# A change to a kernel

A Trainium2 kernel in raw Bass. Each change is traced through the code before it is run; then its result is given, and at the end why.

## The inputs

From the reference program:

~~~python
kernel_name = 'mk_cond_resid_d4_seqx_r2_8cd747'
~~~

The reference program's inputs, by name, type and shape:

~~~text
x: float32 [8, 512, 512]
cond_1024: float32 [8, 512]
mask_Bx1x1xS_ff0: float32 [8, 1, 1, 512]
L0_cond_w_W: float32 [1024, 1024]
L0_cond_w_b: float32 [1024]
L0_cond_wx_W: float32 [512, 512]
L0_cond_wx_b: float32 [512]
L0_cond_wh_W: float32 [512, 512]
L0_cond_wh_b: float32 [512]
L1_cond_Wx: float32 [512, 512]
L1_cond_Wh: float32 [512, 512]
L1_cond_b: float32 [512]
L2_cond_Wx: float32 [512, 512]
L2_cond_Wh: float32 [512, 512]
L2_cond_b: float32 [512]
L3_cond_c_attn_w: float32 [512, 1536]
L3_cond_c_attn_b: float32 [1536]
L3_cond_c_proj_w: float32 [512, 512]
L3_cond_c_proj_b: float32 [512]
L3_cond_uk_w: float32 [512, 512]
L3_cond_uk_b: float32 [512]
L3_cond_uv_w: float32 [512, 512]
L3_cond_uv_b: float32 [512]
~~~

## The kernel

This version passes the check below. Parts that the changes do not touch are left out, as marked.

~~~python
from contextlib import ExitStack
import concourse.bass as bass
from concourse import mybir
F32 = mybir.dt.float32
ALU = mybir.AluOpType
ACT = mybir.ActivationFunctionType
AX = mybir.AxisListType
P = 128
B, T, D = 8, 512, 512
KC = D // P
CH = 16
NCH = T // CH
N = CH * B
G0 = 3 * KC
XW = G0 + KC
SLOTS = 2
LAG12 = [CH + 2, 2 * (CH + 2)]
STEPS = T + LAG12[1]
HR = 2 * CH
XR = 4
TILES = [(b, tc) for tc in range(T // P) for b in range(B)]
# ... lines 22 to 48 left out
HG = 4
HPG = 4
HD = P // HPG
QC = T // P
PER = HG * QC
UNITS = B * PER
EXTRAS = 2
FAR = 32
# ... lines 57 to 60 left out
RING = 3
MASK_STEP = T + 20
EARLY_V = [(0, 0), (0, 1), (0, 2), (1, 1), (1, 2)]
def tail_plan():
    v = [("v", u, c, k) for u, c in EARLY_V for k in range(KC)]
    image = [[("turn", 0, 0), ("turn", 0, 1)], [("turn", 0, 2), ("turn", 0, 3)]]
    image += [[("k", o)] for o in range(KC)]
    image += [[("turn", 1, 0), ("turn", 1, 1)], [("turn", 1, 2), ("turn", 1, 3)]]
    image += [[("image", k)] for k in range(KC)]
    pieces = [[x] for x in v[:8]] + image + [[x] for x in v[8:]]
    plan = {}
    for n in range(T + 1, STEPS):
        plan[n] = pieces.pop(0) if pieces else []
        if n >= T + LAG12[0] and len(layers_of(n)) == 1 and pieces and pieces[0][0][0] != "k":
            plan[n] = plan[n] + (pieces.pop(0) if len(pieces) > STEPS - 1 - n else [])
# ... lines 76 to 81 stand in the diff
        out.append(out[-1] + per_step(n))
    return out
def ring_parts(first):
    slot = first % HR
    head = min(CH, HR - slot)
    return [(0, slot, head)] + ([(head, 0, CH - head)] if head < CH else [])
# ... lines 88 to 91 left out
def columns_of(rows, j):
    return rows.rearrange("p g (q j r) -> p j g q r", q=KC, j=KC)[:, j]
def scan(nc, mem, sems, a):
# ... lines 95 to 103 left out
    tiles = TILES
    last0, last1 = T - CH, T + 2
    def tail_of(n, kind):
        return [x for x in TAIL.get(n, []) if x[0] == kind]
# ... lines 108 to 113 left out
    with nc.Block(no_gpsimd_drain=True) as block:
        @block.sync
        def _(sp):
            def load_tile(i):
                b, tc = tiles[i]
                if i >= XR:
                    sp.wait_ge(s.x_turned, i - XR + 1)
                slot = (i + 1) % XR
                sp.dma_start(mem.xrows[:, slot, :], a["x"][b, tc * P:(tc + 1) * P, :]).then_inc(s.x_in[slot], 16)
            def load_layer(l):
                for dst, src in ((mem.wx[l], a[f"L{l}_Wx"]), (mem.wh12[:, l - 1, :, :], a[f"L{l}_Wh"])):
                    sp.dma_start(dst[:, :, :], src.rearrange("(k p) n -> p k n", p=P)).then_inc(s.layer_in[l - 1], 16)
            for i in range(PRELOADED, len(tiles)):
# ... lines 127 to 130 left out
            sp.wait_ge(s.layer_in[0], 32)
            sp.wait_ge(s.layer_in[1], 32)
            sp.wait_ge(s.x_turned, len(tiles))
            for q, src in enumerate((a["qkv_b"][2 * D:3 * D], a["proj_b"])):
                sp.dma_start(mem.bias_tiles[:, q, :], src.partition_broadcast(P)).then_inc(s.bias_in, 16)
            def load_weights(dst, src, ready):
                sp.dma_start(dst[:, :, :], src.rearrange("(k p) n -> p k n", p=P)).then_inc(ready, 16)
            sp.wait_ge(s.fill_done, nfill[last0])
            load_weights(mem.w_qkv, a["qkv_w"], s.qkv_in)
            sp.wait_ge(s.update_done, T)
# ... lines 141 to 147 stand in the diff
                         allow_slow_non_contiguous=True).then_inc(s.mask_in, 16)
            sp.wait_ge(s.image_made, 1)
            load_weights(mem.w_proj, a["proj_w"], s.proj_in)
            for ready in (s.qkv_in, *s.image_in_rows, s.image_bias_in, s.proj_in):
                sp.wait_ge(ready, 16)
            sp.wait_ge(s.bias_in, 32)
            sp.wait_ge(s.mask_in, 32)
        @block.tensor
        def _(pe):
            def main0(n):
# ... lines 158 to 160 left out
                for k in range(KC):
                    for j in range(KC):
                        mm = pe.matmul(mem.ps0[32 * j:32 * j + B, 0:2 * P],
                                       state[:, k, :], columns_of(mem.wh0[:, k, 0:3:2, :], j),
                                       start=(k == 0), stop=(k == KC - 1))
                mm.then_inc(s.reset_done, 1)
                for k in range(KC):
                    for j in range(KC):
                        mm = pe.matmul(mem.ps0o[32 * j:32 * j + B, 0:P],
                                       state[:, k, :], columns_of(mem.wh0[:, k, 1:2, :], j),
                                       start=(k == 0), stop=(k == KC - 1))
                mm.then_inc(s.update_done, 1)
            def main12(n):
# ... lines 174 to 181 left out
                for k in range(KC):
                    for j in range(KC):
                        mm = pe.matmul(mem.ps12[32 * j:32 * j + B * len(ls), P * l0:P * l1],
# ... lines 185 to 187 left out
                mm.then_inc(s.main12_done, 1)
            def fills(n):
                if n >= 2 and nfill[n - 1]:
                    pe.wait_ge(s.fill_kept, nfill[n - 1])
                for f, (layer, c, g) in enumerate(fills_of(n)):
# ... lines 193 to 197 left out
                    for k in range(KC):
                        rows = stage[layer - 1][:, c % 2, k, :] if layer else mem.first[:, k, :]
                        for j in range(KC):
                            at = g * P + 32 * j
                            mm = pe.matmul(mem.fillps[n % 2][32 * j:32 * (j + 1), f * N:(f + 1) * N],
                                           mem.wx[layer][:, k, at:at + 32], rows,
                                           start=(k == 0), stop=(k == KC - 1))
                    mm.then_inc(s.fill_done, 1)
            def turn_tile(i):
                slot = (i + 1) % XR
                if i < PRELOADED:
                    pe.wait_ge(s.x_early_in, 16 * PRELOADED)
                else:
                    pe.wait_ge(s.x_in[slot], 16 * ((i - PRELOADED) // XR + 1))
                if i >= 3:
                    pe.wait_ge(s.x_kept, i - 2)
                for k in range(KC):
                    mm = pe.transpose(mem.tile_ps[i % 3][:, k * P:(k + 1) * P],
                                      mem.xrows[:, slot, k * P:(k + 1) * P], mem.ident[:, :])
                mm.then_inc(s.x_turned, 1)
            def early_v(u, c, k):
# ... lines 219 to 225 left out
                mm = pe.matmul(mem.vps[q % 2][:, :], X[:, k, u, c * P:(c + 1) * P], mem.w_qkv[:, k, 2 * D:3 * D],
                               start=(k == 0), stop=(k == KC - 1))
                if k == KC - 1:
                    mm.then_inc(s.v_made, 1)
            def turn_image(w, k):
                q = KC * w + k
                pe.wait_ge(s.image_in_rows[w], 16)
                pe.wait_ge(s.x_kept, len(tiles))
                if q >= 2:
                    pe.wait_ge(s.turn_kept, q - 1)
                for o in range(KC):
                    mm = pe.transpose(mem.xps[q % 2][:, o * P:(o + 1) * P],
                                      mem.image_rows[w][:, o, k * P:(k + 1) * P], mem.ident[:, :])
                mm.then_inc(s.turned, 1)
            def image_k(o):
                pe.wait_ge(s.turn_kept, KC)
                for k in range(KC):
                    mm = pe.matmul(mem.kps[:, B * o:B * (o + 1)], mem.image_T[:, k, o * P:(o + 1) * P],
                                   mem.condT[:, k, :], start=(k == 0), stop=(k == KC - 1))
# ... lines 245 to 252 stand in the diff
                for kind, *what in TAIL.get(n, []):
                    if kind == "v":
                        early_v(*what)
                    elif kind == "turn":
                        turn_image(*what)
# ... lines 258 to 272 left out
        def _(act):
# ... lines 274 to 287 left out
            for n in range(STEPS + 1):
                if n and layers_of(n - 1):
                    tanh12(n - 1)
                for i in tiles_of(n - 1):
                    b, tc = tiles[i]
                    act.wait_ge(s.x_turned, i + 1)
# ... lines 294 to 303 left out
                for _, w, k in tail_of(n - 1, "turn"):
# ... lines 305 to 308 left out
                    nc.scalar.copy(mem.image_T[:, k, :], mem.xps[q % 2][:, :]).then_inc(s.turn_kept, 1)
        @block.vector
        def _(dve):
            def pre12(n):
# ... lines 313 to 320 left out
                if len(ls) == 2 and at[0] // CH % 2 == at[1] // CH % 2 and at[0] % CH == at[1] % CH:
                    nc.vector.tensor_tensor(mem.sum12[:, :, :, :], turned[:, :, :, 0:B],
                                            xw12[:, :, at[0] // CH % 2, :, at[0] % CH, :], ALU.add).then_inc(s.pre12, 1)
                    return
                for l in ls:
                    ins = nc.vector.tensor_tensor(mem.sum12[:, l, :, :], turned[:, l, :, 0:B],
                                                  xw12[:, l, at[l] // CH % 2, :, at[l] % CH, :], ALU.add)
                ins.then_inc(s.pre12, 1)
            def keep_fills(n):
                dve.wait_ge(s.fill_done, nfill[n + 1])
                for f, (layer, c, g) in enumerate(fills_of(n)):
                    if layer == 0:
                        at = g if g < 2 * KC else g + KC
                        dst = xw0[:, c % SLOTS, at, :, :]
                        bias = BIAS_AT["w_b"] + g if g < 2 * KC else BIAS_AT["wx_b"] + g - 2 * KC
                    else:
                        dst = xw12[:, layer - 1, c % 2, g, :, :]
                        bias = BIAS_AT[f"b{layer}"] + g
                    ins = nc.vector.tensor_scalar(
# ... lines 340 to 342 left out
            def chunk_sum(layer, c):
# ... lines 344 to 353 left out
                for at, length, states in parts:
                    rows = slice(at, at + length)
                    in_x = X[:, :, :, c * CH + at:c * CH + at + length]
                    if layer < 2:
                        dst = stage[layer][:, c % 2, :, :].rearrange("p k (t b) -> p k t b", b=B)[:, :, rows, :]
                        old = before[:, :, rows, :] if layer else in_x.rearrange("p k b t -> p k t b")
                        ins = nc.vector.tensor_tensor(dst, old, states, ALU.add)
                    else:
                        ins = nc.vector.tensor_tensor(in_x, before[:, :, rows, :].rearrange("p k t b -> p k b t"),
                                                      states.rearrange("p k t b -> p k b t"), ALU.add)
                ins.then_inc(s.chunk_sum, 1)
            def step0(n):
# ... lines 366 to 372 left out
                nc.vector.tensor_tensor(
                    three[:, 0:3:2, :, :],
                    mem.tp0[:, 0:2 * P].rearrange("p (g q c) -> p g q c", g=2, c=32)[:, :, :, 0:B],
                    inputs[:, 0:3:2, :, :], ALU.add).then_inc(s.pre0, 1)
# ... lines 377 to 379 left out
                nc.vector.tensor_tensor(
                    three[:, 1, :, :],
                    mem.tp0[:, 2 * P:3 * P].rearrange("p (q c) -> p q c", c=32)[:, :, 0:B],
                    inputs[:, 1, :, :], ALU.add).then_inc(s.pre0o, 1)
                dve.wait_ge(s.gates0, n + 1)
                nc.vector.tensor_tensor(mem.gated0[:, :, :], mem.gates0[:, 0:KC, :],
                                        mem.pre0[:, 2 * KC:G0, :], ALU.mult).then_inc(s.gated0, 1)
                dve.wait_ge(s.gated0, n + 1)
                nc.vector.tensor_tensor(mem.mem0[:, :, :], mem.gated0[:, :, :],
                                        xw0[:, us, G0:XW, t, :], ALU.add).then_inc(s.memory0, 1)
                dve.wait_ge(s.update0, n + 1)
                nc.vector.tensor_tensor(mem.held0[:, :, :], mem.gates0[:, KC:2 * KC, :],
                                        state, ALU.mult).then_inc(s.held0, 1)
                dve.wait_ge(s.tanh0, n + 1)
                nc.vector.scalar_tensor_tensor(out=mem.fresh0[:, :, :], in0=mem.gates0[:, KC:2 * KC, :],
                                               scalar=1.0, in1=mem.tanh0[:, :, :],
                                               op0=ALU.subtract, op1=ALU.mult).then_inc(s.fresh0, 1)
# ... lines 397 to 402 left out
            for n in range(STEPS + 1):
# ... lines 404 to 415 left out
                for _, u, c, k in tail_of(n - 1, "v"):
                    if k == KC - 1:
# ... lines 418 to 420 left out
                        nc.vector.tensor_tensor(mem.v[:, u, c, :], mem.vps[q % 2][:, :], mem.bias_tiles[:, 0, :],
                                                ALU.add).then_inc(s.v_kept, 1)
                for _, o in tail_of(n - 1, "k"):
                    if o == KC - 1:
                        dve.wait_ge(s.image_k_made, KC)
                        col = BIAS_AT["uk_b"]
# ... lines 427 to 437 stand in the diff
                    nc.vector.memset(mem.neg_later[:, :, QC - 1:QC], HIGHEST)
                    for qc in range(QC - 1):
                        nc.vector.memset(mem.addends[:, TRI[qc]:TRI[qc] + 1], 0.0)
                    masked(nc, mem, s, dve, 0)
                    dve.wait_ge(s.drop_made, 1)
                if MASK_STEP < n <= MASK_STEP + QC:
                    ins = addends(nc, mem, n - MASK_STEP - 1)
                    if n == MASK_STEP + QC:
                        ins.then_inc(s.mask_used, 1)
                if n == MASK_STEP + QC + 1:
                    hidden_extreme(nc, mem, s, dve, 0)
        @block.gpsimd
        def _(pool):
            nc.gpsimd.memset(mem.k_image[:, :, :, :], 0.0).then_inc(s.image_zero, 1)
            nc.gpsimd.memset(mem.drop[:, :], -HIGHEST).then_inc(s.zeroed, 1)
# ... lines 453 to 481 stand in the diff
                    pool.wait_ge(s.head_made, 1)
            pool.wait_ge(s.image_k_kept, 1)
            pool.wait_ge(s.image_zero, 1)
            for g in range(HPG):
                rows = slice(HD * g, HD * (g + 1))
                nc.gpsimd.tensor_copy(mem.k_image[rows, :, :, g], mem.k_column[rows, :, :].rearrange("p h b -> p b h"))
def setup(nc, mem, sems, a):
# ... lines 489 to 491 left out
    loads = [(mem.wx[0][:, :, 0:D], rows_of(a["w_W"][0:D, 0:D])),
             (mem.wx[0][:, :, D:2 * D], rows_of(a["w_W"][0:D, D:2 * D])),
             (mem.wx[0][:, :, 2 * D:3 * D], rows_of(a["wx_W"]))]
    state_loads = [(mem.wh0[:, :, 0:2, :].rearrange("p k g c -> p k (g c)"), rows_of(a["w_W"][D:2 * D, :])),
                   (mem.wh0[:, :, 2, :], rows_of(a["wh_W"]))]
    names = {"w_b": "w_b", "wh_b": "wh_b", "wx_b": "wx_b", "b1": "L1_b", "b2": "L2_b",
             "qkv_b": "qkv_b", "proj_b": "proj_b", "uk_b": "uk_b", "uv_b": "uv_b"}
    with nc.Block(no_gpsimd_drain=True) as block:
        @block.sync
        def _(sp):
            for b in range(B):
                sp.dma_start(mem.xrows[CH * b:CH * (b + 1), 0, :], a["x"][b, 0:CH, :]).then_inc(s.first_in, 16)
            sp.dma_start(mem.cond_rows[0:B, :], a["cond"]).then_inc(s.small_in, 16)
# ... lines 505 to 508 left out
            sp.wait_ge(s.inputs_in[2], 16)
            for i in range(PRELOADED):
                b, tc = TILES[i]
                sp.dma_start(mem.xrows[:, i + 1, :], a["x"][b, tc * P:(tc + 1) * P, :]).then_inc(s.x_early_in, 16)
        @block.scalar
        def _(act):
            for q, (dst, src) in enumerate(loads):
                act.dma_start(dst, src).then_inc(s.inputs_in[q], 16)
            for dst, src in state_loads:
                act.dma_start(dst, src).then_inc(s.weights_in, 16)
            act.wait_ge(s.x_turned, 1)
            nc.scalar.copy(mem.first[:, :, :].rearrange("p k (t b) -> p k b t", b=B),
                           mem.xps[0][:, :].rearrange("p (k b t) -> p k b t", k=KC, b=B)).then_inc(s.copied, 1)
            act.wait_ge(s.weights_in, 16 * len(state_loads))
        @block.gpsimd
        def _(pool):
            nc.gpsimd.memset(mem.ident[:, :], 0.0).then_inc(s.ident, 1)
            pool.wait_ge(s.ident, 1)
            nc.gpsimd.affine_select(out=mem.ident[:, :], in_=mem.ident[:, :], compare_op=ALU.not_equal,
                                    fill=1.0, base=0, pattern=[[-1, P]],
                                    channel_multiplier=1).then_inc(s.ident, 1)
            nc.gpsimd.memset(mem.xw0[:, :, G0 - KC:G0, :, :], 0.0).then_inc(s.zeroed, 1)
        @block.tensor
        def _(pe):
            pe.wait_ge(s.ident, 2)
            pe.wait_ge(s.first_in, 16 * B)
            for k in range(KC):
                mm = pe.transpose(mem.xps[0][:, k * P:(k + 1) * P], mem.xrows[:, 0, k * P:(k + 1) * P], mem.ident[:, :])
            mm.then_inc(s.x_turned, 1)
# ... lines 538 to 545 left out
            for g in range(G0):
# ... lines 547 to 549 left out
                for k in range(KC):
                    for j in range(KC):
                        at = g * P + 32 * j
                        mm = pe.matmul(mem.fillps[g % 2][32 * j:32 * (j + 1), 0:N], mem.wx[0][:, k, at:at + 32],
                                       mem.first[:, k, :], start=(k == 0), stop=(k == KC - 1))
                mm.then_inc(s.fill_done, 1)
        @block.vector
        def _(dve):
# ... lines 558 to 573 left out
            for g in range(G0):
# ... lines 575 to 577 left out
                nc.vector.tensor_scalar(mem.xw0[:, 0, at, :, :],
                                        mem.fillps[g % 2][:, 0:N].rearrange("p (t b) -> p t b", b=B),
                                        mem.biasT[:, bias:bias + 1], None, ALU.add).then_inc(s.fill_kept, 1)
# ... lines 581 to 605 left out
def masked(nc, mem, s, dve, u):
# ... lines 607 to 609 left out
    nc.vector.tensor_scalar(mem.neg_far[:, :], mem.mask_all[:, :], -1.0, -MASK_OUT,
                            ALU.mult, ALU.add).then_inc(s.mask_made, 1)
    nc.vector.tensor_scalar(mem.far_col[:, :], mem.mask_col[:, :], -1.0, -MASK_OUT, ALU.mult, ALU.add)
    dve.wait_ge(s.mask_made, 2 * u + 1)
    for qc in range(QC - 1):
        ins = nc.vector.tensor_reduce(mem.neg_later[:, u % 2, qc:qc + 1], mem.neg_far[:, (qc + 1) * P:T], AX.X, ALU.min)
    ins.then_inc(s.mask_made, 1)
    dve.wait_ge(s.mask_made, 2 * u + 2)
    nc.vector.tensor_scalar(mem.later_max[:, u % 2, :], mem.neg_later[:, u % 2, :], -1.0, None,
                            ALU.mult).then_inc(s.masked_ready, 1)
# ... lines 620 to 634 left out
def attention(nc, mem, sems, a, out):
# ... lines 636 to 643 left out
    def image_of(i):
        return i // QC + 1 if i % QC == 0 and i // QC + 1 < B * HG else None
    def probs_blocks(i):
        u, hg, qc = unit(i)
        return [(g, k) for g in range(HPG) for k in range(qc + 1)]
    def keys_of(qc):
        return slice(0 if qc < QC - 1 else 1, 1 + P * (qc + 1))
    def image_scores(group):
        return mem.image_scores[:, group % 2, :]
    with nc.Block(no_gpsimd_drain=True) as block:
        @block.sync
        def _(sp):
            def load_mask(u):
                if u:
                    sp.wait_ge(s.mask_used, u)
# ... lines 659 to 665 stand in the diff
                for tc in range(QC):
                    if u + 1 < B:
                        sp.wait_ge(s.product_kept, place[u, "proj", tc] + 1)
                    else:
# ... lines 670 to 675 stand in the diff
            def product(u, kind, c):
                n = place[u, kind, c]
                if n:
                    pe.wait_ge(s.product_kept, n)
# ... lines 680 to 689 stand in the diff
                                       mem.w_qkv[:, k, 2 * D:3 * D], start=(k == 0), stop=(k == KC - 1))
                elif kind == "proj":
                    pe.wait_ge(s.weighed_kept, HG * (u + 1))
                    mm = project(bank, u, c, range(HG))
                elif kind == "rows":
                    for k in range(KC):
                        mm = pe.transpose(bank[:, k * P:(k + 1) * P], mem.X[:, k, u, c * P:(c + 1) * P], mem.ident[:, :])
                else:
                    at = (0 if kind == "q" else D) + c * P
                    for k in range(KC):
                        mm = pe.matmul(bank[:, :], mem.w_qkv[:, k, at:at + P], mem.X[:, k, u, :],
                                       start=(k == 0), stop=(k == KC - 1))
                mm.then_inc(s.product_done, 1)
            def project(bank, u, tc, groups):
                for k in groups:
                    mm = pe.matmul(bank[:, :], mem.attnT[u % 2][:, k, tc * P:(tc + 1) * P],
                                   mem.w_proj[:, k, :], start=(k == 0), stop=(k == HG - 1), skip_group_check=True)
                return mm
            def scores(i):
# ... lines 709 to 712 left out
                for g in range(HPG):
                    if i:
                        pe.wait_ge(s.scores_read, HPG * (i - 1) + g + 1)
                    rows = slice(HD * g, HD * (g + 1))
                    pe.matmul(mem.banks[g][:, 0:keys.stop - keys.start], mem.qT[rows, hg % 2, qc * P:(qc + 1) * P],
                              mem.kT[rows, hg % 2, keys], start=True, stop=True).then_inc(s.scores_done, 1)
# ... lines 719 to 723 left out
            def turn(v, first, last):
                u, hg, qc = unit(v)
                blocks = probs_blocks(v)
                for r in range(qc + 2)[first:last]:
# ... lines 728 to 730 left out
                    bank = mem.banks[4 + q % 2]
                    if r <= qc:
                        if r == 0:
                            pe.wait_ge(s.exps_done, HPG * (v + 1))
                        for x, (g, k) in enumerate(blocks[HPG * r:HPG * (r + 1)]):
                            mm = pe.transpose(bank[:, x * P:(x + 1) * P],
                                              mem.probs[qc][:, g, 1 + k * P:1 + (k + 1) * P], mem.ident[:, :])
                    else:
                        pe.wait_ge(s.sums_ready, v + 1)
                        pe.wait_ge(s.extras_in, v + 1)
                        pe.transpose(bank[:, P:2 * P], mem.shares[:, v % RING, :], mem.ident[:, :])
                        mm = pe.transpose(bank[0:EXTRAS * HPG, 0:P], mem.extras[:, v % RING, :], mem.ident[:, :])
                        if image_of(v) is not None:
                            mm = image_products(bank, 2 * P, image_of(v))
                    mm.then_inc(s.turned, 1)
            def weigh(v):
                u, hg, qc = unit(v)
                pe.wait_ge(s.turn_kept, ended[v + 1])
# ... lines 749 to 754 stand in the diff
                for g in range(HPG):
                    at = HD * (HPG * hg + g)
                    pe.matmul(mem.banks[7][HD * g:HD * (g + 1), cols], mem.v_extra[:, u % 2, at:at + HD],
                              mem.probs_extra[:, qc, :], start=True, stop=False, skip_group_check=True)
                for kc in range(qc + 1):
                    for g in range(HPG):
                        at = HD * (HPG * hg + g)
                        x = g * (qc + 1) + kc
                        mm = pe.matmul(mem.banks[7][HD * g:HD * (g + 1), cols], mem.v[:, u % 2, kc, at:at + HD],
                                       mem.probsT[v % 2][:, x * P:(x + 1) * P], start=False, stop=(kc == qc),
                                       skip_group_check=True)
                mm.then_inc(s.weighed, 1)
            product(0, "k", 0)
            product(0, "q", 0)
            image_products(mem.banks[4], 0, 0).then_inc(s.image_made, 1)
            pe.wait_ge(s.image_kept, 1)
            for i in range(UNITS + 3):
# ... lines 772 to 783 left out
                if i >= UNITS and i < UNITS + 2:
                    pe.wait_ge(s.scores_read, HPG * UNITS)
                    for tc in (0, 1) if i == UNITS else (2, 3):
                        project(mem.banks[tc], B - 1, tc, range(HG - 1))
# ... lines 788 to 793 left out
            pe.wait_ge(s.weighed_kept, HG * B)
            for tc in range(QC):
                project(mem.banks[tc], B - 1, tc, [HG - 1]).then_inc(s.projected, 1)
        @block.scalar
        def _(act):
            def exps(i):
                u, hg, qc = unit(i)
                slot = i % RING
# ... lines 802 to 808 stand in the diff
                    nc.scalar.activation(row, row, ACT.Exp, bias=mem.neg_max[:, slot, g:g + 1], scale=-1.0,
                                         accum_out=mem.sums[:, slot, g:g + 1]).then_inc(s.exps_done, 1)
            def keep_turn(v, first, last):
                u, hg, qc = unit(v)
                n = HPG * (qc + 1)
                if first == 0 and v >= 2:
                    act.wait_ge(s.weighed, v - 1)
                for r in range(qc + 2)[first:last]:
                    q = ended[v] + r
                    act.wait_ge(s.turned, q + 1)
                    bank = mem.banks[4 + q % 2]
                    if r <= qc:
                        nc.scalar.copy(mem.probsT[v % 2][:, HPG * r * P:HPG * (r + 1) * P],
                                       bank[:, :]).then_inc(s.turn_kept, 1)
                    else:
                        if qc == 0 and v >= 2 * QC:
                            act.wait_ge(s.weighed_kept, v // QC - 1)
                        rows = slice(FAR * qc, FAR * qc + EXTRAS * HPG)
                        nc.scalar.copy(mem.probs_extra[rows, qc, :], bank[0:EXTRAS * HPG, 0:P])
                        if image_of(v) is not None:
                            nc.scalar.copy(image_scores(image_of(v)),
                                           bank[:, 2 * P:2 * P + HPG]).then_inc(s.image_kept, 1)
                        nc.scalar.copy(mem.shareT[:, v // QC % 2, qc * P:(qc + 1) * P],
                                       bank[:, P:2 * P]).then_inc(s.turn_kept, 1)
            def hidden_exps(u):
# ... lines 834 to 839 left out
                for qc in range(QC - 1):
                    ins = nc.scalar.activation(mem.hidden_col[:, qc, qc + 1:QC], mem.far_col[:, qc + 1:QC], ACT.Exp,
                                               bias=mem.neg_later[:, u % 2, qc:qc + 1], scale=-1.0)
                ins.then_inc(s.hidden_exp, 1)
            hidden_exps(0)
            act.wait_ge(s.image_made, 1)
            nc.scalar.copy(image_scores(0), mem.banks[4][:, 0:HPG]).then_inc(s.image_kept, 1)
            for i in range(UNITS + 2):
# ... lines 848 to 853 left out
                if i % PER == 9 and i // PER + 1 < B:
                    hidden_exps(i // PER + 1)
        @block.vector
        def _(dve):
            def keep(u, kind, c):
                n = place[u, kind, c]
                dve.wait_ge(s.product_done, n + 1)
                bank = mem.banks[6]
                if kind == "k":
                    col = BIAS_AT["qkv_b"] + HG + c
                    nc.vector.tensor_copy(mem.kT[:, c % 2, 0:1], mem.k_column[:, c, u:u + 1])
                    ins = nc.vector.tensor_scalar(mem.kT[:, c % 2, 1:1 + T], bank[:, :], mem.biasT[:, col:col + 1],
                                                  None, ALU.add)
                elif kind == "q":
                    ins = nc.vector.tensor_scalar(mem.qT[:, c % 2, :], bank[:, :], -HD ** -0.5,
                                                  mem.q_bias[:, c:c + 1], ALU.mult, ALU.add)
# ... lines 870 to 878 stand in the diff
                else:
                    ins = add_rows(u, c, bank)
                ins.then_inc(s.product_kept, 1)
            def rows_at(u, tc):
                return mem.X[:, :, u, tc * P:(tc + 1) * P]
            def add_rows(u, tc, bank):
                dve.wait_ge(s.product_kept, place[u, "rows", tc] + 1)
                return nc.vector.tensor_tensor(rows_at(u, tc), bank[:, :].rearrange("p (k c) -> p k c", k=KC),
                                               rows_at(u, tc), ALU.add)
            def scores_of(i):
                u, hg, qc = unit(i)
                n = P * (qc + 1)
                slot = i % RING
                if i >= RING:
                    dve.wait_ge(s.turned, ended[i - RING + 1])
                    dve.wait_ge(s.exps_done, HPG * (i - RING + 1))
                keys = keys_of(qc)
                m = keys.stop - keys.start
                for g in range(HPG):
                    dve.wait_ge(s.scores_done, HPG * i + g + 1)
                    nc.vector.tensor_tensor_reduce(
                        out=mem.probs[qc][:, g, keys], in0=mem.banks[g][:, 0:m],
                        in1=mem.addends[:, TRI[qc]:TRI[qc] + m], scale=1.0, scalar=HIGHEST,
                        op0=ALU.add, op1=ALU.min,
                        accum_out=mem.minima[:, slot, g:g + 1]).then_inc(s.scores_read, 1)
                dve.wait_ge(s.scores_read, HPG * (i + 1))
                if qc < QC - 1:
                    nc.vector.tensor_scalar(mem.neg_max[:, slot, :], mem.minima[:, slot, :],
                                            mem.neg_hidden[:, u % 2, qc:qc + 1], None, ALU.min)
                else:
                    dve.wait_ge(s.image_kept, i // QC + 1)
                    nc.vector.scalar_tensor_tensor(out=mem.neg_max[:, slot, :], in0=mem.minima[:, slot, :],
                                                   scalar=mem.neg_hidden[:, u % 2, qc:qc + 1],
                                                   in1=image_scores(i // QC), op0=ALU.min, op1=ALU.min)
                diag = mem.probs[qc][:, :, 1 + qc * P:1 + n]
                nc.vector.tensor_tensor(diag, diag, mem.replacing[:, qc, :].unsqueeze(1).to_broadcast([P, HPG, P]),
                                        ALU.min).then_inc(s.minima_ready, 1)
            def sums_of(i):
# ... lines 917 to 923 stand in the diff
                nc.vector.reciprocal(mem.shares[:, slot, :].rearrange("p (g c) -> p g c", g=HPG),
                                     mem.sums[:, slot, :].unsqueeze(2).to_broadcast([P, HPG, HD])).then_inc(s.sums_ready, 1)
# ... lines 926 to 932 stand in the diff
            keep(0, "q", 0)
            hidden_weights(0)
            for i in range(UNITS + 3):
                u, l = i // PER, i % PER
# ... lines 937 to 942 left out
                if i >= 6 and i % QC == 2:
                    hg = i // QC - 1
                    dve.wait_ge(s.weighed, i - 2)
                    dve.wait_ge(s.turn_kept, ended[i - 2])
                    nc.vector.tensor_tensor(mem.attnT[hg // HG % 2][:, hg % HG, :], mem.banks[7][:, :],
                                            mem.shareT[:, hg % 2, :], ALU.mult).then_inc(s.weighed_kept, 1)
                if u + 1 < B:
# ... lines 950 to 953 left out
                    if l >= 12:
                        ins = addends(nc, mem, l - 12)
                        if l == 15:
                            ins.then_inc(s.mask_used, 1)
# ... lines 958 to 962 left out
        def _(pool):
            def image_in(i):
                u, hg, qc = unit(i)
                pool.wait_ge(s.image_kept, i // QC + 1)
                nc.gpsimd.tensor_copy(mem.probs[qc][:, :, 0], image_scores(i // QC)).then_inc(s.image_in, 1)
# ... lines 968 to 974 stand in the diff
                if i:
                    extras_in(i - 1)
class Signals:
    def __init__(self, sem):
        self.all = []
        def new(name):
            self.all.append(sem(name))
            return self.all[-1]
# ... lines 983 to 989 left out
        self.zeroed = new("zeroed")
        self.ident = new("ident")
        self.x_turned = new("x_turned")
# ... lines 993 to 1018 left out
        self.image_bias_in = new("image_bias_in")
# ... lines 1020 to 1026 left out
        self.layer_in = [new(f"layer{l}_in") for l in (1, 2)]
        self.turned = new("turned")
        self.turn_kept = new("turn_kept")
        self.image_made = new("image_made")
        self.image_zero = new("image_zero")
# ... lines 1032 to 1038 stand in the diff
        self.scores_done = new("scores_done")
        self.scores_read = new("scores_read")
        self.minima_ready = new("minima_ready")
        self.exps_done = new("exps_done")
        self.sums_full = new("sums_full")
        self.sums_ready = new("sums_ready")
        self.weighed = new("weighed")
# ... lines 1046 to 1059 left out
def build(nc, a, out):
    mem = Mem()
    with ExitStack() as ctx:
        def sb(stack, name, shape):
            return stack.enter_context(nc.sbuf_tensor(name, shape, F32))
        def bank(name):
# ... lines 1066 to 1069 left out
        mem.sem_range = range(nums[0], nums[sems.once])
        banks = [bank(f"bank{q}") for q in range(8)]
        mem.ps0, mem.ps12, mem.ps0o = banks[0:3]
        mem.fillps = banks[4:6]
        mem.xps = banks[6:8]
        mem.tile_ps = [banks[6], banks[7], banks[3]]
        mem.X = sb(ctx, "X", [P, KC, B, T])
        mem.ident = sb(ctx, "ident", [P, P])
        mem.biasT = sb(ctx, "biasT", [P, NBIAS])
        mem.condT = sb(ctx, "condT", [P, KC, B])
        mem.banks = banks
        mem.w_qkv = sb(ctx, "w_qkv", [P, KC, 3 * D])
        mem.wh0 = sb(ctx, "wh0", [P, KC, G0 // KC, D])
        parts = mem.wh0[:, :, :, :].rearrange("p k g c -> p (k g c)").rearrange("p (s k n) -> p s k n", s=3, k=KC)
        mem.w_proj, *mem.attnT = (parts[:, q, :, :] for q in range(3))
        mem.image_T, mem.image_rows = mem.w_proj, mem.attnT
        mem.v = sb(ctx, "v", [P, 2, QC, D])
        mem.xw0 = mem.v[:, :, :, :].rearrange("p u k d -> p (u k d)").rearrange("p (s g t b) -> p s g t b", s=SLOTS, g=XW, t=CH)
# ... lines 1088 to 1099 stand in the diff
        stage0 = sums[:, :].rearrange("p (s k n) -> p s k n", s=2, k=KC)
        mem.neg_far = sums[:, 0:T]
        mem.replacing = sums[:, T:2 * T].rearrange("p (k c) -> p k c", k=QC)
        wx1 = sb(ctx, "wx1", [P, KC * D])
        mem.addends = wx1[:, 0:TRI[-1]]
        mem.mask_all = wx1[:, TRI[-1]:TRI[-1] + T]
        at = TRI[-1] + T
        mem.mask_col, mem.far_col, mem.neg_inside = (wx1[:, at + QC * q:at + QC * (q + 1)] for q in range(3))
        at += 3 * QC
        mem.neg_later, mem.later_max, mem.neg_hidden, mem.tail_sum = (
            wx1[:, at + 2 * QC * q:at + 2 * QC * (q + 1)].rearrange("p (u k) -> p u k", u=2) for q in range(4))
        at += 8 * QC
        mem.hidden_col = wx1[:, at:at + (QC - 1) * QC].rearrange("p (q k) -> p q k", q=QC - 1)
        at += (QC - 1) * QC
        mem.image_scores = wx1[:, at:at + 2 * HPG].rearrange("p (x g) -> p x g", x=2)
        at += 2 * HPG
        mem.sums = wx1[:, at:at + RING * HPG].rearrange("p (x g) -> p x g", x=RING)
        mem.drop = sb(ctx, "drop", [P, P])
        mem.k_image = sb(ctx, "k_image", [P, B, HG, HPG])
        mem.k_column = sb(ctx, "k_column", [P, HG, B])
        mem.q_bias = sb(ctx, "q_bias", [P, HG])
        mem.vps = [banks[3], banks[0]]
        mem.kps = banks[2]
# ... lines 1123 to 1146 left out
        mem.qT = sb(ctx, "qT", [P, 2, T])
        mem.kT = sb(ctx, "kT", [P, 2, 1 + T])
        mem.probs = [sb(ctx, f"probs{qc}", [P, HPG, 1 + P * (qc + 1)]) for qc in range(QC)]
        mem.probsT = [sb(ctx, f"probsT{q}", [P, HPG * P * (3 + q)]) for q in range(2)]
        mem.extras = sb(ctx, "extras", [P, RING, HPG * EXTRAS])
        mem.shares = sb(ctx, "shares", [P, RING, P])
        mem.shareT = sb(ctx, "shareT", [P, 2, T])
        mem.v_extra = sb(ctx, "v_extra", [P, 2, D])
        mem.minima = sb(ctx, "minima", [P, RING, HPG])
        mem.neg_max = sb(ctx, "neg_max", [P, RING, HPG])
# ... lines 1157 to 1180 left out
~~~

## The check

Each version is built for the chip and then run in the instruction-level simulator with its race detector on. The run must end, and the outputs must be finite and agree with the reference within bounds. A version can fail by a data race, a semaphore race, a deadlock, NaN or inf, wrong values, a read of memory that it has not written, or a refusal by the build. The simulator fills memory that was never written with NaN and refuses most reads of bytes that still belong to an earlier tile.

## Change 1, to the kernel above

~~~diff
--- before.py
+++ after.py
@@ -76,6 +76,7 @@
     assert not pieces
     return plan
 TAIL = tail_plan()
+IMAGE_KEPT = 1 + max(n for n in TAIL if ("image", KC - 1) in TAIL[n])
 def counts(per_step):
     out = [0]
     for n in range(STEPS + 1):
@@ -141,7 +142,7 @@
             load_weights(mem.image_rows[0], a["uk_w"], s.image_in_rows[0])
             load_weights(mem.image_rows[1], a["uv_w"], s.image_in_rows[1])
             sp.wait_ge(s.chunk_sum, summed[0, NCH - 1])
-            sp.dma_start(mem.v_rows[:, :], a["uv_b"].partition_broadcast(B)).then_inc(s.image_bias_in, 16)
+            sp.dma_start(mem.v_rows[:, :], a["uv_b"].partition_broadcast(P)).then_inc(s.image_bias_in, 16)
             sp.wait_ge(s.fill_done, nfill[last1])
             sp.dma_start(mem.mask_all[:, :], a["mask"][0, :].partition_broadcast(P)).then_inc(s.mask_in, 16)
             sp.dma_start(mem.mask_col[:, :], a["mask"][0, :].rearrange("(k p) -> p k", p=P),
@@ -245,8 +246,9 @@
                 mm.then_inc(s.image_k_made, 1)
             def image_v(k):
                 pe.wait_ge(s.turn_kept, 2 * KC)
-                mm = pe.matmul(mem.xps[0][0:B, :], mem.condT[:, k, :], mem.image_T[:, k, :],
-                               start=(k == 0), stop=(k == KC - 1))
+                for q in range(QC):
+                    mm = pe.matmul(mem.xps[0][FAR * q:FAR * q + B, :], mem.condT[:, k, :], mem.image_T[:, k, :],
+                                   start=(k == 0), stop=(k == KC - 1))
                 if k == KC - 1:
                     mm.then_inc(s.image_made, 1)
             def tail(n):
@@ -427,11 +429,12 @@
                         nc.vector.tensor_tensor(mem.k_column[:, :, :], mem.kps[:, 0:HG * B].rearrange("p (h b) -> p h b", b=B),
                                                 mem.biasT[:, col:col + HG].unsqueeze(2).to_broadcast([P, HG, B]),
                                                 ALU.add).then_inc(s.image_k_kept, 1)
-                for _, k in tail_of(n - 1, "image"):
-                    if k == KC - 1:
-                        dve.wait_ge(s.image_made, 1)
-                        dve.wait_ge(s.image_bias_in, 16)
-                        nc.vector.tensor_tensor(mem.v_rows[0:B, :], mem.xps[0][0:B, :], mem.v_rows[0:B, :], ALU.add)
+                q = n - IMAGE_KEPT
+                if 0 <= q < QC:
+                    dve.wait_ge(s.image_made, 1)
+                    dve.wait_ge(s.image_bias_in, 16)
+                    rows = slice(FAR * q, FAR * q + B)
+                    nc.vector.tensor_tensor(mem.v_rows[rows, :], mem.xps[0][rows, :], mem.v_rows[rows, :], ALU.add)
                 if n == MASK_STEP:
                     dve.wait_ge(s.fill_done, nfill[last1])
                     nc.vector.memset(mem.tail_sum[:, :, :], 0.0)
@@ -453,29 +456,17 @@
             pool.wait_ge(s.zeroed, 1)
             nc.gpsimd.affine_select(out=mem.drop[:, :], in_=mem.drop[:, :], compare_op=ALU.is_ge, fill=FAR_UP, base=0,
                                     pattern=[[-1, P]], channel_multiplier=1).then_inc(s.drop_made, 1)
-            pool.wait_ge(s.x_turned, len(tiles))
-            nc.gpsimd.memset(mem.pick[:, :, :], 0.0).then_inc(s.zeroed, 1)
-            pool.wait_ge(s.zeroed, 2)
-            for q in range(QC):
-                ins = nc.gpsimd.memset(mem.pick[:, :, FAR * q + 1:FAR * q + EXTRAS * HPG:EXTRAS], 1.0)
-            ins.then_inc(s.picked, 1)
-            pool.wait_ge(s.picked, 1)
-            nc.gpsimd.affine_select(out=mem.pick[:, :, :], in_=mem.pick[:, :, :], compare_op=ALU.is_ge, fill=0.0, base=0,
-                                    pattern=[[-1, B], [0, P]], channel_multiplier=1).then_inc(s.picked, 1)
-            pool.wait_ge(s.picked, 2)
-            nc.gpsimd.affine_select(out=mem.pick[:, :, :], in_=mem.pick[:, :, :], compare_op=ALU.is_ge, fill=0.0, base=0,
-                                    pattern=[[1, B], [0, P]], channel_multiplier=-1).then_inc(s.picked, 1)
             pool.wait_ge(s.fill_done, nfill[last0])
             nc.gpsimd.memset(mem.probs_extra[:, :, :], 0.0)
             pool.wait_ge(s.chunk_sum, summed[0, NCH - 1])
             nc.gpsimd.memset(mem.hidden_w[:, :, :], 0.0)
             nc.gpsimd.memset(mem.head_block[:, :], 1.0).then_inc(s.zeroed, 1)
-            pool.wait_ge(s.zeroed, 3)
+            pool.wait_ge(s.zeroed, 2)
             for sign in (1, -1):
                 for q in range(QC):
                     rows = mem.head_block[FAR * q:FAR * (q + 1), :].rearrange("p (g c) -> p g c", g=HPG)
                     ins = nc.gpsimd.affine_select(out=rows, in_=rows, compare_op=ALU.is_ge, fill=0.0,
-                                                  base=1 if sign > 0 else 0, pattern=[[2 * sign, HPG], [0, HD]],
+                                                  base=0, pattern=[[sign, HPG], [0, HD]],
                                                   channel_multiplier=-sign)
                 ins.then_inc(s.head_made, 1)
                 if sign > 0:
@@ -659,7 +650,18 @@
                 sp.dma_start(mem.mask_all[:, :], a["mask"][u, :].partition_broadcast(P)).then_inc(s.mask_in, 16)
                 sp.dma_start(mem.mask_col[:, :], a["mask"][u, :].rearrange("(k p) -> p k", p=P),
                              allow_slow_non_contiguous=True).then_inc(s.mask_in, 16)
+            def load_image_rows(u):
+                if u >= 2:
+                    sp.wait_ge(s.weighed, PER * (u - 1))
+                for g in range(HPG):
+                    dst = mem.v_extra[HPG + g:HPG + g + FAR * (QC - 1) + 1:FAR, u % 2, :].rearrange("p (h x) -> p h x", h=HG)
+                    src = mem.v_rows[u:u + FAR * (QC - 1) + 1:FAR, :].rearrange("p (h x) -> p h x", h=HG)
+                    sp.dma_start(dst[:, :, HD * g:HD * (g + 1)],
+                                 src[:, :, HD * g:HD * (g + 1)]).then_inc(s.image_rows_in[u % 2], 16)
             load_mask(1)
+            sp.wait_ge(s.extra_zero, 1)
+            load_image_rows(0)
+            load_image_rows(1)
             for u in range(B):
                 if u + 2 < B:
                     load_mask(u + 2)
@@ -670,6 +672,8 @@
                         sp.wait_ge(s.out_rows, tc + 1)
                     sp.dma_start(out[u, tc * P:(tc + 1) * P, :].rearrange("t (k c) -> t k c", k=KC),
                                  mem.X[:, :, u, tc * P:(tc + 1) * P]).then_inc(s.out_sent, 16)
+                if u + 2 < B:
+                    load_image_rows(u + 2)
             sp.wait_ge(s.out_sent, 16 * QC * B)
         @block.tensor
         def _(pe):
@@ -680,10 +684,9 @@
                 bank = mem.banks[6]
                 if kind == "hidden":
                     pe.wait_ge(s.hidden_ready, u + 1)
-                    pe.matmul(bank[:, :], mem.pick[:, u, :], mem.v_rows[:, :], start=True, stop=False)
                     for kc in range(1, QC):
                         mm = pe.matmul(bank[:, :], mem.hidden_w[:, kc - 1, :], mem.v[:, u % 2, kc, :],
-                                       start=False, stop=(kc == QC - 1))
+                                       start=(kc == 1), stop=(kc == QC - 1))
                 elif kind == "v":
                     for k in range(KC):
                         mm = pe.matmul(bank[:, :], mem.X[:, k, u, c * P:(c + 1) * P],
@@ -749,6 +752,7 @@
                 if qc == 0:
                     if v % PER == 0:
                         pe.wait_ge(s.product_kept, place[u, "hidden", 0] + 1)
+                        pe.wait_ge(s.image_rows_in[u % 2], 16 * HPG * (u // 2 + 1))
                     if v:
                         pe.wait_ge(s.weighed_kept, v // QC)
                 cols = slice(qc * P, (qc + 1) * P)
@@ -802,7 +806,7 @@
                 act.wait_ge(s.minima_ready, i + 1)
                 if qc == QC - 1:
                     act.wait_ge(s.image_in, i // QC + 1)
-                nc.scalar.activation(mem.extras[:, slot, 0:EXTRAS * HPG:EXTRAS], mem.neg_max[:, slot, :], ACT.Exp,
+                nc.scalar.activation(mem.extras[:, slot, 0:HPG], mem.neg_max[:, slot, :], ACT.Exp,
                                      bias=mem.later_max[:, u % 2, qc:qc + 1])
                 for g in range(HPG):
                     row = mem.probs[qc][:, g, :]
@@ -870,9 +874,12 @@
                 elif kind == "v":
                     ins = nc.vector.tensor_tensor(mem.v[:, u % 2, c, :], bank[:, :], mem.bias_tiles[:, 0, :], ALU.add)
                 elif kind == "hidden":
-                    ins = nc.vector.tensor_tensor(mem.v_extra[:, u % 2, :].rearrange("p (h c) -> p h c", h=HG),
-                                                  bank[:, :].rearrange("p (h c) -> p h c", h=HG),
-                                                  mem.head_block[:, :].unsqueeze(1).to_broadcast([P, HG, P]), ALU.mult)
+                    dve.wait_ge(s.extra_zero, 1)
+                    for q in range(QC - 1):
+                        rows = slice(FAR * q, FAR * q + HPG)
+                        ins = nc.vector.tensor_tensor(mem.v_extra[rows, u % 2, :].rearrange("p (h c) -> p h c", h=HG),
+                                                      bank[rows, :].rearrange("p (h c) -> p h c", h=HG),
+                                                      mem.head_block[rows, :].unsqueeze(1).to_broadcast([HPG, HG, P]), ALU.mult)
                 elif kind == "rows":
                     ins = nc.vector.tensor_tensor(rows_at(u, c), bank[:, :].rearrange("p (k c) -> p k c", k=KC),
                                                   mem.bias_tiles[:, 1, :].rearrange("p (k c) -> p k c", k=KC), ALU.add)
@@ -917,7 +924,7 @@
                 u, hg, qc = unit(i)
                 slot = i % RING
                 dve.wait_ge(s.exps_done, HPG * (i + 1))
-                nc.vector.scalar_tensor_tensor(out=mem.sums[:, slot, :], in0=mem.extras[:, slot, 0:EXTRAS * HPG:EXTRAS],
+                nc.vector.scalar_tensor_tensor(out=mem.sums[:, slot, :], in0=mem.extras[:, slot, 0:HPG],
                                                scalar=mem.tail_sum[:, u % 2, qc:qc + 1], in1=mem.sums[:, slot, :],
                                                op0=ALU.mult, op1=ALU.add).then_inc(s.sums_full, 1)
                 dve.wait_ge(s.sums_full, i + 1)
@@ -926,7 +933,7 @@
             def hidden_weights(u):
                 dve.wait_ge(s.hidden_exp, u + 1)
                 for qc in range(QC - 1):
-                    dst = mem.hidden_w[:, qc:QC - 1, FAR * qc:FAR * qc + EXTRAS * HPG:EXTRAS]
+                    dst = mem.hidden_w[:, qc:QC - 1, FAR * qc:FAR * qc + HPG]
                     ins = nc.vector.tensor_copy(dst, mem.hidden_col[:, qc, qc + 1:QC].unsqueeze(2).to_broadcast([P, QC - 1 - qc, HPG]))
                 ins.then_inc(s.hidden_ready, 1)
             keep(0, "k", 0)
@@ -968,7 +975,8 @@
             def extras_in(i):
                 u, hg, qc = unit(i)
                 pool.wait_ge(s.exps_done, HPG * (i + 1))
-                nc.gpsimd.tensor_copy(mem.extras[:, i % RING, 1:EXTRAS * HPG:EXTRAS], mem.probs[qc][:, :, 0]).then_inc(s.extras_in, 1)
+                nc.gpsimd.tensor_copy(mem.extras[:, i % RING, HPG:EXTRAS * HPG], mem.probs[qc][:, :, 0]).then_inc(s.extras_in, 1)
+            nc.gpsimd.memset(mem.v_extra[:, :, :], 0.0).then_inc(s.extra_zero, 1)
             for i in range(UNITS + 1):
                 if i < UNITS and i % QC == QC - 1:
                     image_in(i)
@@ -1032,7 +1040,8 @@
         self.image_kept = new("image_kept")
         self.image_in = new("image_in")
         self.extras_in = new("extras_in")
-        self.picked = new("picked")
+        self.extra_zero = new("extra_zero")
+        self.image_rows_in = [new(f"image_rows_in{q}") for q in range(2)]
         self.hidden_ready = new("hidden_ready")
         self.product_done = new("product_done")
         self.product_kept = new("product_kept")
@@ -1088,12 +1097,11 @@
         rows = sb(ctx, "rows", [P, XR, D])
         mem.xrows = rows
         mem.bias_tiles = rows[:, 0:2, :]
-        mem.pick = rows[0:B, 2:4, :].rearrange("p a d -> p (a d)").rearrange("p (b c) -> p b c", b=B)
         mem.probs_extra = sb(ctx, "probs_extra", [P, QC, P])
         mem.first = mem.probs_extra
         states = sb(ctx, "states", [P, SLOTS * KC * CH * B])
         mem.h0 = states[:, :].rearrange("p (s k t b) -> p s k t b", s=SLOTS, k=KC, t=CH)
-        mem.v_rows = states[0:B, 0:D]
+        mem.v_rows = states[:, 0:D]
         mem.hidden_w = states[:, D:D + (QC - 1) * P].rearrange("p (k c) -> p k c", k=QC - 1)
         mem.head_block = states[:, D + (QC - 1) * P:D + QC * P]
         sums = sb(ctx, "sums0", [P, 2 * KC * N])
~~~

### Trace

1. Hunks in order.
- `IMAGE_KEPT` is a new step constant derived from `TAIL`.
- The `uv_b` broadcast goes to P rows of `v_rows`.
- `image_v` writes four quadrants of `xps[0]` (bank 6).
- The DVE bias add is spread over four steps.
- Pool loses the `pick` block, the `zeroed` wait goes from 3 to 2, and the `head_block` pattern changes.
- SP gains `load_image_rows` (`v_rows` to `v_extra`, semaphore `image_rows_in`).
- The hidden product loses its `pick` matmul, and `weigh` gains a wait.
- `extras`, `sums` and `hidden_w` use contiguous columns.
- The hidden keep is split into three quadrants.
- Pool zeroes `v_extra` (`extra_zero`).
- Signals and `v_rows` are redefined.

2. Step numbers. STEPS = 512+36 = 548, and the plan covers n = 513..547. The pieces are 8 v, 2 turn, 4 k, 2 turn, 4 image, 12 v, which makes 32. Eight v fill 513..520, turns 521..522, k 523..526, turns 527..528, image 529..532. From n = 530 a second piece is taken only if more pieces remain than STEPS-1-n. At 530, 14 remain against 17; later both numbers shrink together, so none is doubled. Hence `IMAGE_KEPT` = 533. The adds run at n = 533, 534, 535 and 536, inside `range(STEPS + 1)`.

3. Does bank 6 stay intact until step 536? Its other uses are `xps[0]`, `tile_ps[0]` and the turns. Late v pieces (533..544) use `vps = [banks[3], banks[0]]`, and `kps` is bank 2. Image turn q=6 used `xps[0]`, and `image_v` waits for `turn_kept` 8. No printed writer comes after `image_made`.

4. `image_v` issues q = 0..3 per k, with output rows 0:8, 32:40, 64:72, 96:104. Each `start=(k == 0)` clears bits in its own quadrant only, since the Trainium skill's PSUM page makes the zero region bank × written quadrants. So interleaved groups in distinct quadrants do not clear each other. The increment sits on the last matmul (k=3, q=3), and matmuls complete in program order, so `image_made` covers all four. The wait that loads `w_proj` over `image_T` is covered too.

5. Does the wider DMA into `states[:, 0:512]` race with readers of `h0`? It follows `update_done` T and `chunk_sum` `summed[0, NCH - 1]`. The instructions on `h0` span partitions 0..127 in one access, so the waits that protected rows 0..7 also protect 8..127. `hidden_w` and `head_block` begin at columns 512 and 896, disjoint from it. The add uses `v_rows[rows]` and `xps[0][rows]`, same quadrant, after `image_bias_in` 16.

6. The removed Pool block carried `x_turned`, `zeroed` 2 and `picked` 1 and 2. `x_turned` guarded `rows[0:B, 2:4]`, the home of `pick`. The next Pool write, `probs_extra` (aliasing `first`), has its own `fill_done` wait. `zeroed` in scan is now raised by `drop` (1) and `head_block` (2), so waiting for 2 means the same event as 3 did. No other printed line waits on `zeroed` at 3.

7. `head_block`: the passes are g - p >= 0 and p - g >= 0, with p counted from each quadrant start. The result is 1 only at p = g: row 0 for columns 0..31, row 3 for 96..127. Rows 0..3 of a quadrant are the only ones read now, matching hidden heads 0..3.

8. Hidden product: `hidden_w` columns 32qc..32qc+3 are filled for k from qc up and the rest were zeroed. The bank starts at kc == 1 with start True, adds kc = 2, and stops at kc = 3. All 128 output rows are written. The keep reads rows 0:4, 32:36 and 64:68; shapes are [4, 4, 128] on output, bank and broadcast. Every operand starts in one quadrant, with only one input from PSUM. The third instruction increments `product_kept`, and the DVE queue is strict FIFO, so the earlier two precede it.

9. Rows 96:100 are not written by the keep. Does `weigh` read them unwritten? Its lhsT is `v_extra[:, u % 2, at:at + HD]`, all 128 rows. The Pool memset covers all of `v_extra`, both slots, and `extra_zero` gates both DVE and SP. Row 96+g therefore stays 0, correct for qc = 3, which has no later keys; rows 8..31 of each quadrant are 0 and finite.

10. `load_image_rows(u)`: for g=0, u=0 the destination partitions are `4:101:32` = 4, 36, 68, 100 and the sources `0:97:32` = 0, 32, 64, 96, shape [4, 4, 32]. For g=3, u=7 they are 7, 39, 71, 103 from 7, 39, 71, 103. All lie under 128, and all sources were written by step 5's adds. The partition step is in dim 0 and later dims stay in the row, which respects the DMA page's warning on non-leading dims. The last dim is 128 contiguous bytes. Columns 128h + 32g equal `at = HD * (HPG * hg + g)`, so image row 4+g holds head g's slice.

11. Do the image DMA and the DVE hidden keep clash? The DMA writes rows 4..7 of each quadrant and the DVE rows 0..3. The bytes are disjoint, as are the four DMAs' partitions among themselves. A detector working on bounding boxes would object; nothing shown says it does.

12. Reuse. For u=2 SP waits `weighed` 16, meaning weigh(15), the last of u=0, is done. For u=7 it waits 96, the end of u=5. PE waits `image_rows_in[u % 2]` at 64*(u//2+1): u=0 64, u=2 128, u=7 256. Each batch is 4 × 16 = 64. Could u=2's increments satisfy u=0's wait? They are issued only after weigh(0..15), which lie beyond that wait, so the total is unambiguous and all four completions are required.

13. Deadlock. SP first waits `mask_used` 1, already given at the end of scan, then `extra_zero`, which Pool raises before any wait of its own. Rows for u+2 are issued after `product_kept` of proj(u, 3), and that proj needs `weighed_kept` 4(u+1). So the `weighed` wait 16(u+1) is already met. The proj must precede weigh(16(u+2)) on PE; the exact placement is left out, but proj(u) reads `attnT[u % 2]`, which unit u+2 overwrites soon after, so the placement in batch u+1 is implied. SP's `load_mask(u + 2)` needs `mask_used` u+2, raised at l = 15 of batch u. No cycle appears.

14. `extras`: ACT writes 0:4, Pool 4:8, `sums_of` reads 0:4. The transpose puts hidden shares in rows 32qc..+3 and image shares in +4..+7 of `probs_extra`, agreeing with steps 8 and 10. The denominators still use the hidden part plus the accumulated rows. `v_rows` is read in attention after the block boundary; the printed lines show no other tenant of `states` columns 0:512. Two semaphores net are added.

15. No fault was found. The riskiest new access is the late DMA rewriting `v_extra[u % 2]` under PE reads, closed by `sp.wait_ge(s.weighed, PER * (u - 1))` together with PE's `image_rows_in` wait. Residual risk lies in the hidden placement of proj and the strided partition slices. The forecast is a pass.

Verdict before the run: it passes the check (chance of passing: 83 in 100).

### Result

The version failed with a data race.

~~~text
RaceCondition: Single-core race (core 0)
WRITE(v_extra) without proper synchronization with prior op WRITE(v_extra) that updates image_rows_in0 to 16, but this WRITE only waited on image_rows_in0 >= 0. The prior op is SDMA packets on HWDGE queue of SP (qSPDynamicHW) engines 0,1,2,3 (#65 on engine 0).
The two writes touch different bytes of one aligned 4-byte SBUF block, which the hardware read-modify-writes as a unit.
Prior Instruction I-56408 :  SP DMACopy wait:S[extra_zero]>=1 out=[dt.float32@v_extra_set+4096:[[32768, 4], [128, 4], [1, 32]]] in=[dt.float32@states_set:[[32768, 4], [128, 4], [1, 32]]] queue=qSPDynamicHW mode=Copy oob_is_err=True cce_op=AluOpType.bypass single_packet=False ant_dge_precooked=False  update:S[image_rows_in0]+=16
Current Instruction I-64974 : DVE TensorTensor out=[dt.float32@v_extra_set+32768:[[1024, 4], [1, 512]]] in=[dt.float32@bank6_set+16384:[[512, 4], [1, 512]], dt.float32@states_set+33664:[[1024, 4], [0, 4], [1, 128]]] op=AluOpType.mult 
~~~

## Trying a fix

The message names two unordered writers of `v_extra`. I-56408 is `load_image_rows(0)`, g = 0: offset 4096 over a row of 1024 is partition 4, and step 32768 gives 36, 68, 100. I-64974 is the hidden keep, q = 1: offset 32768 is partitions 32..35, slot 0. The bytes differ, as step 11 says, but rows 32..35 lie inside span 4..100; q = 0 lies outside and drew no report, so the overlap test likely uses spans. Both wait for `extra_zero`, neither for the other. The added `load_image_rows` lacks that order. DVE waiting for the rows could deadlock if the left-out `place` puts hidden before proj(u-2, 3). SP waiting for the hidden keep is safe: `weigh` already needs that keep. One line covers every u.

~~~diff
--- before.py
+++ after.py
@@ -652,4 +652,5 @@
                              allow_slow_non_contiguous=True).then_inc(s.mask_in, 16)
             def load_image_rows(u):
+                sp.wait_ge(s.product_kept, place[u, "hidden", 0] + 1)
                 if u >= 2:
                     sp.wait_ge(s.weighed, PER * (u - 1))
~~~

Each image load now follows all three hidden writes of its unit. The next keep in that slot follows `weigh`, which waited for the rows, through PE order and `product_done`. The hidden product of u needs `load_mask(u)`, which SP issues earlier, so no cycle appears. Counts and space are unchanged. The remaining risk is a later fault the first one hid, such as the four interleaved DMAs of one batch, though these drew no report. Chance of passing: 85 in 100.

The patched version passed the check.

The pass confirms that a wait between the two writers satisfies the check; the patched version was not run on a chip. Because the rows are disjoint, it adds more order than the bytes need. Two claims of the try rest on `place`, whose lines are left out: that a DVE wait could deadlock, and that the next keep in a slot follows `weigh` in PE order. "The hidden product of u needs `load_mask(u)`" fails for u = 0, whose mask loads in `scan`.

## Why change 1 failed

The check demands an order between the two writers, and the message gives as its reason that they touch different bytes of one aligned 4-byte block. By the message's own offsets the two writes lie in different partitions, so the printed addresses show no such shared block. That the check compares spans is inferred from the silence on q = 0. Before the change the hidden keep was the one writer of `v_extra` in the printed lines, so no such wait was needed. The Trainium skill's DMA page gives a read-modify-write below 512 B, and these runs are 128 B, but the two writes share no partition. Harm on a chip therefore looks unlikely; it was not run.

The trace in hindsight. Step 11 was the one that went wrong. It found the exact pair and wrote "A detector working on bounding boxes would object; nothing shown says it does", then left it open. It took disjoint bytes to need no order in this checker. The printed code already showed that the wait on `image_rows_in` stood only in `weigh`, on PE, and that the strided extent also encloses the keep's rows 64..67.

Step 15 named the late DMA against PE reads as the riskiest access, though that is the pair with waits on both sides. The DMA against the DVE keep of the same unit had none in the printed lines until the patched version. The recounts in steps 2, 10 and 12 (step 533, rows 4 to 100, values 64, 128, 256 and 96) hold.

To carry over. When a change splits one tile between a DMA with a partition stride and an engine writing rows between the strided ones, look for an order between the two writers, by a direct wait or through a chain of waits: here a wait held only by their common reader did not satisfy the race detector, though the rows were disjoint.
